# Softmax hand-offs among VectorE, ScalarE and TensorE: finer-grained row maxima, exponentials and probability transposes

A Trainium2 kernel in raw Bass, reviewed for correctness before it was run.

## The reference

~~~python
import numpy as np
import jax
import jax.numpy as jnp
def _softmax(x, axis=-1):
    return jax.nn.softmax(x, axis=axis)
def _gelu(x):
    return jax.nn.gelu(x, approximate=True)
def _silu(x):
    return jax.nn.silu(x)
def _sigmoid(x):
    return jax.nn.sigmoid(x)
def _layernorm(x, axis=-1, eps=1e-05):
    m = jnp.mean(x, axis=axis, keepdims=True)
    v = jnp.var(x, axis=axis, keepdims=True)
    return (x - m) / jnp.sqrt(v + eps)
def _scatter_add(tgt, idx, src, axis=0):
    return tgt.at[idx].add(src)
def _segment_sum(src, seg, n):
    return jax.ops.segment_sum(src, seg, n)
kernel_name = 'mk_flamingo_gated_d1_seqx_r8_3669c9'
def setup_inputs(seed: int=0):
    np.random.seed(seed)
    _w = jnp.asarray
    def _rec_inputs():
        import jax
        import jax.numpy as jnp
        _rk = jax.random.key(seed)
        x = 7.22e-05 + 1 * jax.random.normal(jax.random.fold_in(_rk, 1), (32, 128, 128), jnp.float32)
        _lenS = 128 - jax.random.randint(jax.random.fold_in(_rk, 7), (32,), 0, max(1, 128 // 4) + 1, jnp.int32)
        _lenS2 = 120 - jax.random.randint(jax.random.fold_in(_rk, 8), (32,), 0, max(1, 120 // 4) + 1, jnp.int32)
        _ctx_1024P = jax.random.normal(jax.random.fold_in(_rk, 11), (32, 16, 128), jnp.float32)
        _ctx_1024c = jax.random.dirichlet(jax.random.fold_in(_rk, 511), 0.3 * jnp.ones((16,), jnp.float32), (32, 120))
        _ctx_1024t = jnp.einsum('bsk,bkd->bsd', _ctx_1024c, _ctx_1024P)
        _ctx_1024t = _ctx_1024t * jax.lax.rsqrt(jnp.mean(jnp.square(_ctx_1024t)) + 1e-12) * 0.953939
        ctx_1024 = 4.13588e-05 + 0.999923 * (_ctx_1024t + 0.3 * jax.random.normal(jax.random.fold_in(_rk, 611), (32, 120, 128), jnp.float32))
        _validS = jnp.arange(128)[None, :] < _lenS[:, None]
        _validS2 = jnp.arange(120)[None, :] < _lenS2[:, None]
        _causal = jnp.tril(jnp.ones((128, 128), dtype=bool))
        mask_SxS2_ik0 = jnp.where(jnp.broadcast_to(_validS2[0:1, :], (128, 120)), 0, 1).astype(jnp.int32)
        _g = jax.random.normal(jax.random.fold_in(_rk, 9001), (2, 1), jnp.float32)
        _g = jnp.sign(_g) * jnp.maximum(jnp.abs(_g), 1.0) + (_g == 0) * 1.0
        g_xattn = _g[0]
        g_ffn = _g[1]
        return (x, ctx_1024, mask_SxS2_ik0, g_xattn, g_ffn)
    x, ctx_1024, mask_SxS2_ik0, g_xattn, g_ffn = _rec_inputs()
    def _L0_xattn_setup():
        import jax, jax.numpy as jnp
        import numpy as np
        D_MODEL = 128
        N_HEADS = 16
        D_K = D_MODEL // N_HEADS
        B, L = (4, 256)
        key = jax.random.key(seed)
        ks = jax.random.split(key, 12)
        s_in = 1.0 / np.sqrt(D_MODEL)
        inp = {'Q': jax.random.normal(ks[0], (B, L, D_MODEL), jnp.float32), 'K': jax.random.normal(ks[1], (B, L, D_MODEL), jnp.float32), 'V': jax.random.normal(ks[2], (B, L, D_MODEL), jnp.float32), 'attn_mask': jnp.tril(jnp.ones((L, L), jnp.int32)), 'Wq': jax.random.normal(ks[3], (D_MODEL, D_MODEL), jnp.float32) * s_in, 'bq': jnp.zeros((D_MODEL,), jnp.float32), 'Wk': jax.random.normal(ks[4], (D_MODEL, D_MODEL), jnp.float32) * s_in, 'bk': jnp.zeros((D_MODEL,), jnp.float32), 'Wv': jax.random.normal(ks[5], (D_MODEL, D_MODEL), jnp.float32) * s_in, 'bv': jnp.zeros((D_MODEL,), jnp.float32), 'Wo': jax.random.normal(ks[6], (D_MODEL, D_MODEL), jnp.float32) * s_in, 'bo': jnp.zeros((D_MODEL,), jnp.float32)}
        return inp
    _L0_xattn_all = _L0_xattn_setup()
    _L0_xattn_in = {k: v for k, v in _L0_xattn_all.items() if k in ('Wq', 'bq', 'Wk', 'bk', 'Wv', 'bv', 'Wo', 'bo')}
    del _L0_xattn_all
    def _L0_ffn_setup():
        import jax, jax.numpy as jnp
        import numpy as np
        D_MODEL = 128
        D_FF = 512
        N_EXPERTS = 8
        TOP_K = 2
        S, B = (256, 4)
        key = jax.random.key(seed)
        ks = jax.random.split(key, 7)
        sc_in = 1.0 / np.sqrt(D_MODEL)
        sc_ff = 1.0 / np.sqrt(D_FF)
        return {'x': jax.random.normal(ks[0], (S, B, D_MODEL), dtype=jnp.float32), 'gate_w': jax.random.uniform(ks[1], (D_MODEL, N_EXPERTS), jnp.float32, -sc_in, sc_in), 'gate_b': jnp.zeros((N_EXPERTS,), jnp.float32), 'w1': jax.random.uniform(ks[2], (N_EXPERTS, D_MODEL, D_FF), jnp.float32, -sc_in, sc_in), 'b1': jax.random.uniform(ks[3], (N_EXPERTS, D_FF), jnp.float32, -sc_in, sc_in), 'w2': jax.random.uniform(ks[4], (N_EXPERTS, D_FF, D_MODEL), jnp.float32, -sc_ff, sc_ff), 'b2': jax.random.uniform(ks[5], (N_EXPERTS, D_MODEL), jnp.float32, -sc_ff, sc_ff)}
    _L0_ffn_all = _L0_ffn_setup()
    _L0_ffn_in = {k: v for k, v in _L0_ffn_all.items() if k in ('gate_w', 'gate_b', 'w1', 'b1', 'w2', 'b2')}
    del _L0_ffn_all
    return {'x': x, 'ctx_1024': ctx_1024, 'mask_SxS2_ik0': mask_SxS2_ik0, 'g_xattn': g_xattn, 'g_ffn': g_ffn, 'L0_xattn_Wq': _L0_xattn_in['Wq'], 'L0_xattn_bq': _L0_xattn_in['bq'], 'L0_xattn_Wk': _L0_xattn_in['Wk'], 'L0_xattn_bk': _L0_xattn_in['bk'], 'L0_xattn_Wv': _L0_xattn_in['Wv'], 'L0_xattn_bv': _L0_xattn_in['bv'], 'L0_xattn_Wo': _L0_xattn_in['Wo'], 'L0_xattn_bo': _L0_xattn_in['bo'], 'L0_ffn_gate_w': _L0_ffn_in['gate_w'], 'L0_ffn_gate_b': _L0_ffn_in['gate_b'], 'L0_ffn_w1': _L0_ffn_in['w1'], 'L0_ffn_b1': _L0_ffn_in['b1'], 'L0_ffn_w2': _L0_ffn_in['w2'], 'L0_ffn_b2': _L0_ffn_in['b2']}
def reference(x, ctx_1024, mask_SxS2_ik0, g_xattn, g_ffn, L0_xattn_Wq, L0_xattn_bq, L0_xattn_Wk, L0_xattn_bk, L0_xattn_Wv, L0_xattn_bv, L0_xattn_Wo, L0_xattn_bo, L0_ffn_gate_w, L0_ffn_gate_b, L0_ffn_w1, L0_ffn_b1, L0_ffn_w2, L0_ffn_b2):
    import jax
    import jax.numpy as jnp
    def _L0_xattn_ref(Q, K, V, Wq, bq, Wk, bk, Wv, bv, Wo, bo, attn_mask):
        import jax, jax.numpy as jnp
        import numpy as np
        D_MODEL = 128
        N_HEADS = 16
        D_K = D_MODEL // N_HEADS
        B, L = (4, 256)
        Bq, Lq, D = Q.shape
        Lk = K.shape[1]
        q = (Q @ Wq.T + bq).reshape(Bq, Lq, N_HEADS, D_K).transpose(0, 2, 1, 3)
        k = (K @ Wk.T + bk).reshape(Bq, Lk, N_HEADS, D_K).transpose(0, 2, 1, 3)
        v = (V @ Wv.T + bv).reshape(Bq, Lk, N_HEADS, D_K).transpose(0, 2, 1, 3)
        scores = jnp.einsum('bhqd,bhkd->bhqk', q, k) / jnp.sqrt(jnp.float32(D_K))
        mask = attn_mask[None, None, :, :]
        scores = jnp.where(mask == 0, jnp.float32(-jnp.inf), scores)
        attn = jax.nn.softmax(scores, axis=-1)
        out = jnp.einsum('bhqk,bhkd->bhqd', attn, v)
        out = out.transpose(0, 2, 1, 3).reshape(Bq, Lq, D)
        return out @ Wo.T + bo
    def _L0_ffn_ref(x, gate_w, gate_b, w1, b1, w2, b2):
        import jax, jax.numpy as jnp
        import numpy as np
        D_MODEL = 128
        D_FF = 512
        N_EXPERTS = 8
        TOP_K = 2
        S, B = (256, 4)
        s, b, d = x.shape
        T = s * b
        x_flat = x.reshape(T, d)
        scores = x_flat @ gate_w + gate_b
        topk_vals, topk_idx = jax.lax.top_k(scores, TOP_K)
        topk_probs = jax.nn.softmax(topk_vals, axis=-1)
        tok = jnp.arange(T)[:, None]
        combine_w = jnp.zeros((T, N_EXPERTS), x.dtype).at[tok, topk_idx].add(topk_probs)
        h = jax.nn.relu(jnp.einsum('td,edf->etf', x_flat, w1) + b1[:, None, :])
        y = jnp.einsum('etf,efd->etd', h, w2) + b2[:, None, :]
        out = jnp.einsum('te,etd->td', combine_w, y)
        return out.reshape(s, b, d)
    x = x + jnp.tanh(g_xattn[0]) * _L0_xattn_ref(_layernorm(x, axis=-1), ctx_1024, ctx_1024, L0_xattn_Wq, L0_xattn_bq, L0_xattn_Wk, L0_xattn_bk, L0_xattn_Wv, L0_xattn_bv, L0_xattn_Wo, L0_xattn_bo, mask_SxS2_ik0)
    x = x + jnp.tanh(g_ffn[0]) * _L0_ffn_ref(_layernorm(x, axis=-1), L0_ffn_gate_w, L0_ffn_gate_b, L0_ffn_w1, L0_ffn_b1, L0_ffn_w2, L0_ffn_b2)
    return x
_drawn_inputs = setup_inputs
def setup_inputs(seed=0):
    import zlib
    import numpy as np
    out = dict(_drawn_inputs(seed))
    spreads = {'L0_xattn_bq': (0.0, 0.279),
     'L0_xattn_bk': (0.0, 0.8),
     'L0_xattn_bv': (0.0, 0.1),
     'L0_xattn_bo': (0.0, 0.1),
     'L0_ffn_gate_b': (0.0, 0.1)}
    factors = {'L0_ffn_b1': 4.807, 'L0_ffn_b2': 3.967}
    for name, (base, spread) in spreads.items():
        noise = np.random.default_rng([zlib.crc32(name.encode()), seed]).standard_normal(out[name].shape)
        drawn = base * np.exp(spread * noise) if base else spread * noise
        out[name] = jnp.asarray(drawn.astype(out[name].dtype))
    for name, factor in factors.items():
        out[name] = (out[name] * factor).astype(out[name].dtype)
    return out
~~~

## The kernel before

This version passed the check below.

Parts that the change does not touch are left out, as marked.

~~~python
from contextlib import ExitStack
import concourse.bass as bass
from concourse import mybir
F32 = mybir.dt.float32
F32R = mybir.dt.float32r
BF16 = mybir.dt.bfloat16
I32 = mybir.dt.int32
U32 = mybir.dt.uint32
ALU = mybir.AluOpType
ACT = mybir.ActivationFunctionType
AX_X = mybir.AxisListType.X
B, LQ, D = 32, 128, 128
LK = 120
NH, DK = 16, 8
NE, FF = 8, 512
NC = FF // 128
GB = 4
NG = B // GB
HG = 4
NHG = NH // HG
NP = GB * NHG
TOK = GB * LQ
KEYS = GB * LK
EPS = 1e-5
MASKED = -float(2 ** 100)
QUAD = 32
NR = GB * NG + 6
EXTRAS = {0: (("V", 0), ("C", 1)), 1: (("K", 1), ("PROJ", -1)),
          2: (("Z", 1), ("Q", 1)), 3: (("Z2", -1), ("GATE", -1))}
FIRST = ("C", "K", "Z", "Q", "V")
SB = (5, 1, 2)
NB = len(SB)
SB0 = [sum(SB[:b]) for b in range(NB)]
LAST = [SB0[b] + SB[b] for b in range(NB)]
TS = 256
TH = TS // 128
FULL = [(2 * n * TOK - NE * (TS - 1)) // TS for n in LAST[:-1]]
HS = 128
SINGLES = NE + 1
PAIRED = ((2 * NG * TOK + NE * (HS - 1)) // HS - SINGLES + 1) // 2
NTB = [n - b for n, b in zip(FULL + [PAIRED], [0] + FULL)] + [SINGLES]
UNIT = [TS] * NB + [HS]
NPH = len(NTB)
NTM = max(NTB)
CAP = NG * TOK
NJ = CAP // TS
ROWS = NE * CAP + NE * TS
W_B1 = FF + NC * D
W_B2 = W_B1 + NC
WROW = W_B2 + D
NW = 6
NZ = 6
ROUTE_1, ROUTE = 4, 17
R_COUNT = 10
R_POS = 13
NTAB = 12
ZW, Z_TOK, Z_EXP = D + 4, D, D + 1
NYO = 10
NDP = NYO + 6
TRASH = 2 + NDP * TS
UB = GB // 2
NU = B // UB
NYG = 6
NPT = 8
ZROW = 8 * ZW
NIT = 48
LEAD = TH + 1
OPENING = ((-2, (0, 1)), (-1, (2,)))
CA = NC // TH
PAIRS = 4
DRAIN_PAIRS = {32: 4, 33: 3, 34: 2, 35: 3, 36: 2, 37: 2}
NEVER = 10 ** 6
def tile_order():
# ... lines 74 to 76 left out
    for i in range(pairs):
        order.append((NB - 1, i))
        if i % run == run - 1:
            two = range(single, min(single + 2, SINGLES))
            order += [(NB, c) for c in two]
            single += len(two)
    return order + [(NB, c) for c in range(single, SINGLES)]
TILES = tile_order()
NT = len(TILES)
def halves(n):
    return UNIT[TILES[n][0]] // HS
HALF = [(n, r) for n in range(NT) for r in range(halves(n))]
NH2 = len(HALF)
HALF0 = [HALF.index((n, 0)) for n in range(NT)] + [NH2]
SUBS = 2 * (NH2 + TH)
def round_plan():
    subs, k, j = {}, B, 0
    while j < SUBS and k < NR:
        n = 2 * DRAIN_PAIRS.get(k, PAIRS)
        subs[k] = list(range(j, min(j + n, SUBS)))
        j, k = j + n, k + 1
    return subs
PLAN = round_plan()
OPEN = B - 1
ROUND_OF = {j: k for k, js in PLAN.items() for j in js}
PLANNED = len(ROUND_OF)
BEHIND = {1 + n: key for n, key in enumerate([(0, 4)] + [(1, part) for part in range(5)])}
BEHIND.update({PLANNED // 2 + n: key for n, key in enumerate([(2, part) for part in range(5)] + [(3, part) for part in range(4)])})
BESIDE = {n: (NG - 3, 4 + n) for n in range(GB)}
BESIDE.update({6 + n: (NG - 2, n) for n in range(2 * GB)})
BESIDE.update({16 + n: (NG - 1, n) for n in range(2 * GB)})
ROOT_AT = 6
FIRST_SUB = min(PLAN, default=B)
LAST_U = min(NHG * (FIRST_SUB - 1) + 1, NHG * B - 1)
STEPS = [o[0] for o in OPENING] + list(range(SUBS // 2))
STEP = {i: m for m, i in enumerate(STEPS)}
def rows_in(i):
    if i < 0:
        return dict(OPENING)[i]
    return (i + LEAD,) if i + LEAD < NH2 else ()
def rows_out(i):
    return i - TH if i >= TH else None
def chunks(i):
    n, r = HALF[i]
    each = NC // halves(n)
    return range(r * each, (r + 1) * each)
ZT_THROUGH = [sum(1 for i in STEPS[:m + 1] if rows_in(i)) for m in range(len(STEPS))]
YO_THROUGH = [sum(1 for i in STEPS[:m + 1] if rows_out(i) is not None) for m in range(len(STEPS))]
H_THROUGH = [sum(len(chunks(i)) for i in range(a + 1)) for a in range(NH2)]
def send_plan():
    plan, sent = {}, 0
    for i in range(NH2 + TH):
        most = (i % 4 == 1) if i in BESIDE else 1 if i <= max(BESIDE) else 1 + (i % 3 == 0)
        made = max(i - TH + 1, 0)
        n = made - sent if i == NH2 + TH - 1 else min(most, made - sent)
        plan[i] = list(range(sent + TH, sent + TH + n))
        sent += n
    return plan
SEND = send_plan()
STEP_OF_ROWS = {q: m for m, i in enumerate(STEPS) for q in rows_in(i)}
def late_u(a):
    return a % 2 == 0
def in_u(n):
    return n % 2 == 1 and n <= LAST_U
def prior_t(n):
    return max([m for m in range(max(n - 3, 0), n) if in_u(m) == in_u(n)], default=-1)
def entries_of(k):
    G, p = divmod(k, GB)
    found = []
    for one in EXTRAS[p]:
        F = G + one[1] if one else -1
        if one and (0 < F if one[0] in FIRST else 0 <= F) and F < NG:
            found.append((one[0], F))
        else:
            found.append(None)
    if p == 1 and not found[0] and 0 <= G - 2 < NG:
        found[0] = ("RANK", G - 2)
    return found
def riding(F):
    return ("RANK", F) not in ENTRY
def entry_order():
    order = [(name, 0) for name in FIRST]
    for k in range(NR):
        order += [key for key in entries_of(k) if key]
    return {key: n for n, key in enumerate(order)}
ENTRY = entry_order()
def rank_with(k):
    G, p = divmod(k + 1, GB)
    return G - 2 if p == 1 and 0 <= G - 2 < NG and riding(G - 2) else None
def at(group, per_group, k):
    return group * per_group + k
def wait(eng, sem, value):
    if value > 0:
        eng.wait_ge(sem, value)
def build(nc, x, ctx, mask, g_x, g_f, wq, bq, wk, bk, wv, bv, wo, bo, gate_w, gate_b, w1, b1, w2, b2,
          ident, sel, iota, hmask, out):
    with ExitStack() as es:
        def sb(name, shape, dt=F32):
            return es.enter_context(nc.sbuf_tensor(name, shape, dt))
        def ps(name):
            return es.enter_context(nc.psum_tensor(name, [128, 512], F32))
        def sem(name):
            return es.enter_context(nc.semaphore(name))
        zs = nc.dram_tensor("zs", [ROWS, ZW], F32, kind="Internal").ap()
        res = nc.dram_tensor("res", [TRASH + 2 * B * LQ, D], F32, kind="Internal").ap()
        wpk = nc.dram_tensor("wpk", [NE, 128, WROW], F32, kind="Internal").ap()
        b2d = nc.dram_tensor("b2d", [NE, D], F32, kind="Internal").ap()
        X = sb("X", [128, B, D])
        ctx_sb = sb("ctx_sb", [LK, B, D])
        I = sb("I", [128, 128])
        I_q = sb("I_q", [128, QUAD], BF16)
        iota_sb = sb("iota_sb", [128, NE])
        it_i = sb("it_i", [128, NIT], I32)
        it = sb("it", [128, NIT])
        tok_i = sb("tok_i", [128, B], I32)
        tokf = sb("tokf", [128, B])
        tri_i = sb("tri_i", [128, 128], I32)
# ... lines 194 to 200 left out
        upto = sb("upto", [128, NE, NE])
        hm = sb("hm", [128, HG])
        mb_q = sb("mb_q", [128, NHG, LK], BF16)
        mask_i = sb("mask_i", [128, NHG, LK], I32)
        mtmp = sb("mtmp", [128, 4])
        gx = sb("gx", [128, 1])
# ... lines 207 to 236 left out
        Q = sb("Q", [128, 2, TOK])
        Kb = sb("Kb", [128, 2, HG, KEYS])
        Kt = sb("Kt", [128, KEYS])
        Vm = sb("Vm", [LK, 2, GB * HG, NHG * (32 + DK)])
        oneV = sb("oneV", [LK, NHG, 32])
        nmax = sb("nmax", [128, 4, HG])
        P = sb("P", [128, 4, HG, LK])
        PT = sb("PT", [LK, NPT, HG * LQ])
        orec = sb("orec", [128, LQ])
        OT = sb("OT", [128, 2, TOK])
# ... lines 247 to 260 left out
        CU = sb("CU", [128, B + 1, NE], F32R)
# ... lines 262 to 285 left out
        H = sb("H", [128, 2, NC, TS])
# ... lines 287 to 292 left out
        spare = sb("spare", [128, 1])
        Sb = [ps(f"S{g}") for g in range(NHG)]
        Tb = ps("T")
        Eb = ps("E")
        Ob = ps("O")
        Ub = ps("U")
        in_begin = sem("in_begin")
        in_id = sem("in_id")
        in_first = sem("in_first")
        in_mask = sem("in_mask")
        in_wv = sem("in_wv")
        in_const = sem("in_const")
        in_x = [sem(f"in_x{r}") for r in range(2)]
        in_ctx = [sem(f"in_ctx{r}") for r in range(3)]
        b2t_done = sem("b2t_done")
        b2d_done = sem("b2d_done")
        wpk_done = sem("wpk_done")
        zs_clear = sem("zs_clear")
        out_done = sem("out_done")
        prep_dve = sem("prep_dve")
        prep_pool = sem("prep_pool")
        tanh_done = sem("tanh_done")
        const_done = sem("const_done")
        bvo_ready = sem("bvo_ready")
        e_ready = sem("e_ready")
        e_free = sem("e_free")
        s_ready = sem("s_ready")
        s_free = sem("s_free")
        ln1_step = sem("ln1_step")
        rstd1_done = sem("rstd1_done")
        z1_done = sem("z1_done")
        max_done = sem("max_done")
        t_ready = sem("t_ready")
        pt_act = sem("pt_act")
        pt_dve = sem("pt_dve")
        pv_done = sem("pv_done")
        kb_done = sem("kb_done")
        kb_first = sem("kb_first")
        o_free = sem("o_free")
        orec_done = sem("orec_done")
        xb_done = sem("xb_done")
        ln2_step = sem("ln2_step")
        rstd2_done = sem("rstd2_done")
        z2_done = sem("z2_done")
        b2p_ready = sem("b2p_ready")
        route_step = sem("route_step")
        rank_read = sem("rank_read")
        ediff_done = sem("ediff_done")
        pw_step = sem("pw_step")
        table_step = sem("table_step")
        tot_read = sem("tot_read")
        used_step = sem("used_step")
        scat = [sem(f"scat{r}") for r in range(2)]
        w_in = [sem(f"w_in{r}") for r in range(NW)]
        z_in = [sem(f"z_in{r}") for r in range(NZ)]
        zt_done = sem("zt_done")
        u_ready = sem("u_ready")
        h_done = sem("h_done")
        y_ready = sem("y_ready")
        yo_done = sem("yo_done")
        dsum_done = sem("dsum_done")
        y_out = [sem(f"y_out{r}") for r in range(NYO)]
        yg_in = [sem(f"yg_in{r}") for r in range(NYG)]
# ... lines 356 to 359 left out
        N_FIRST = 16 * 5
        N_MASK = 16 * NHG * NHG
        N_CONST = 16 * 9
        N_WPK = 16 * (NE + 3)
        X_PARTS = ((GB, 2 * GB), (2 * GB, B))
        C_PARTS = ((0, GB), (GB, 2 * GB), (2 * GB, B))
# ... lines 366 to 369 left out
        def bank(*key):
            return Sb[ENTRY[key]] if ENTRY[key] < NHG else Eb
        def ranked(eng, F):
            if riding(F):
                eng.wait_ge(rank_read, sum(1 for f in range(F + 1) if riding(f)))
            else:
                freed(eng, "RANK", F)
        def ready(eng, *key):
# ... lines 378 to 380 left out
        def copied(eng, n):
            if n >= 0 and n % NHG >= 2:
                eng.wait_ge(pt_act, 2 * (n // NHG) + n % NHG - 1)
            elif n >= 0:
                eng.wait_ge(pt_dve, 2 * (n // NHG) + n % NHG + 1)
        def t_bank(n):
            return Ub if in_u(n) else Tb
        def u_bank(a):
            return Tb if late_u(a) else Ub
        def y_bank(m):
            return Sb[m % 2]
        def sent(r, n):
            return 16 * sum(halves(m) for m in range(r, n, NYO))
        def stored(eng):
            for r in range(NYO):
# ... lines 396 to 400 left out
        def h_part(q):
            return slice(q % 2 * HS, q % 2 * HS + HS)
        def unit_x(u):
            return X[:, u * UB:(u + 1) * UB, :]
        @block.sync
        def _(sp):
# ... lines 407 to 420 left out
            for dst, src in ((wo_sb[:], wo), (bv_sb[:], bv), (wg_sb[:], gate_w), (b2_sb[:], b2)):
                sp.dma_start(dst, src).then_inc(in_const, 16)
            for r, (b0, b1_) in enumerate(X_PARTS):
                sp.dma_start(X[:, b0:b1_, :], x[b0:b1_].rearrange("b q d -> q b d")).then_inc(in_x[r], 16)
                c0, c1 = C_PARTS[r + 1]
# ... lines 426 to 440 left out
            def load_w(n):
                ph, i = TILES[n]
                wait(sp, yo_done, HALF0[max(n - NW + 1, 0)])
                if i == 0:
                    table_ready(sp, ph)
# ... lines 446 to 469 left out
            for n in range(NT):
                ahead = FULL[-1] if ROUND_OF.get(2 * HALF0[n + 1] - 1, NEVER) <= GB * (NG + 1) + 1 else NT
                while z_next < min(n + NZ, ahead) or w_next < min(n + NW, ahead):
                    if z_next < min(n + NZ, ahead):
# ... lines 474 to 487 left out
        def _(pe):
            mm = nc.tensor.matmul
            def entry(*key):
                if ENTRY[key] >= len(FIRST):
                    pe.wait_ge(e_free, ENTRY[key])
                return bank(*key)
# ... lines 494 to 499 left out
            def c_entry(G):
                a = entry("C", G)
                pe.wait_ge(in_ctx[min(G, 2)], 16)
                for i in range(GB):
                    last = nc.tensor.transpose(a[:, i * LK:(i + 1) * LK], ctx_sb[:, G * GB + i, :], I[0:LK, 0:LK])
                last.then_inc(e_ready, 1)
            def k_entry(G):
                a = entry("K", G)
                freed(pe, "C", G)
                mm(a[:, 0:KEYS], wk_sb[:].rearrange("p g r -> p (g r)"), cT[:], start=True, stop=True).then_inc(e_ready, 1)
            def q_entry(G):
                a = entry("Q", G)
                freed(pe, "Z", G)
                mm(a[:], wq_sb[:].rearrange("p g r -> p (g r)"), z1T[:], start=True, stop=True).then_inc(e_ready, 1)
            def v_entry(G):
                a = entry("V", G)
                freed(pe, "C", G)
                for i in range(GB):
                    last = mm(a[0:LK, i * D:(i + 1) * D], cT[:, i * LK:(i + 1) * LK], wv_sb[:], start=True, stop=True)
                last.then_inc(e_ready, 1)
            def add_masks(k):
                if k == 0:
                    for name in FIRST[0:NHG]:
                        freed(pe, name, 0)
                else:
                    pe.wait_ge(s_free, NHG * k)
                for g in range(NHG):
                    for r in range(NHG):
                        rows, c = slice(QUAD * r, QUAD * r + QUAD), QUAD * ((r + g) % NHG)
                        mm(Sb[g][c:c + QUAD, 0:HG * LK].rearrange("p (j k) -> p j k", j=HG), I_q[rows, :],
                           mb_q[rows, g, :].unsqueeze(1).broadcast_to((QUAD, HG, LK)), start=True, stop=False,
                           tile_position=(QUAD * r, c))
            def scores(k):
                G, i = divmod(k, GB)
                if i == 0:
                    freed(pe, "Q", G)
                    pe.wait_ge(kb_done, G + 1)
                    pe.wait_ge(kb_first, 1)
                for g in range(NHG):
                    r = slice(32 * g, 32 * g + 32)
                    mm(Sb[g][:, 0:HG * LK].rearrange("p (j k) -> p j k", j=HG), Q[r, G % 2, i * LQ:(i + 1) * LQ],
                       Kb[r, G % 2, :, i * LK:(i + 1) * LK], start=False, stop=True,
                       tile_position=(32 * g, 0)).then_inc(s_ready, 1)
            def transposes(n):
                pe.wait_ge(s_free, n + 1)
                copied(pe, prior_t(n))
                for j in range(HG):
                    last = nc.tensor.transpose(t_bank(n)[0:LK, j * LQ:(j + 1) * LQ], P[:, n % 4, j, :], I[:])
                last.then_inc(t_ready, 1)
            def values(k):
                G, i = divmod(k, GB)
                copied(pe, NHG * k + 1)
                copied(pe, NHG * k + NHG - 1)
                if i == 0:
                    freed(pe, "V", G)
                pe.wait_ge(o_free, k + 1)
                for g in range(NHG):
                    for j in range(HG):
                        mm(Ob[32 * j:32 * j + 32, 0:LQ], Vm[:, G % 2, i * HG + j, 32 * g:32 * g + 32],
                           PT[:, (NHG * k + g) % NPT, j * LQ:(j + 1) * LQ],
                           start=(g == 0), stop=(g == NHG - 1), tile_position=(0, 32 * j))
            def sums(k):
                for g in range(NHG):
                    for j in range(HG):
                        last = mm(Ob[32 * j:32 * j + 32, LQ:2 * LQ], oneV[:, g, :],
                                  PT[:, (NHG * k + g) % NPT, j * LQ:(j + 1) * LQ],
                                  start=(g == 0), stop=(g == NHG - 1), tile_position=(0, 32 * j))
                F = rank_with(k)
                if F is not None:
                    last = ranks(F, Ob[:, 2 * LQ:512])
                last.then_inc(pv_done, 1)
            def proj_entry(G):
                a = entry("PROJ", G)
                pe.wait_ge(o_free, at(G, GB, GB) + 1)
                for i in range(GB):
                    last = mm(a[:, i * D:(i + 1) * D], OT[:, G % 2, i * LQ:(i + 1) * LQ], wo_sb[:], start=True, stop=True)
                last.then_inc(e_ready, 1)
            def z2_entry(F):
# ... lines 578 to 582 left out
            def gate_entry(F):
                a = entry("GATE", F)
                freed(pe, "Z2", F)
                for i in range(GB):
                    last = mm(a[:, i * NE:(i + 1) * NE], z2T[:, i * LQ:(i + 1) * LQ], wg_sb[:], start=True, stop=True)
                last.then_inc(e_ready, 1)
            def ranks(F, a):
                c0 = F * GB
                pe.wait_ge(route_step, at(F, ROUTE, R_COUNT))
                mm(a[:, 0:GB * NE], tri[:], Mh[:].rearrange("p i e -> p (i e)"), start=True, stop=False)
                last = mm(a[:, 0:GB * NE], ones[:], CU[:, c0:c0 + GB, :].rearrange("p i e -> p (i e)"), start=False,
                          stop=True)
                if F + 1 in LAST:
                    last = mm(a[:, GB * NE:(GB + 1) * NE], ones[:], CU[:, c0 + GB, :], start=True, stop=True)
                return last
            def rank_entry(F):
# ... lines 599 to 602 left out
            def first_product(a):
# ... lines 604 to 608 left out
                elif late_u(a):
                    copied(pe, NHG * B - 1)
                else:
                    copied(pe, LAST_U)
                rows = zT[:, a // 2 % 2, :] if halves(n) == TH else zt_part(a)
                w = halves(n) * HS
                for c, h in enumerate(chunks(a)):
                    last = mm(u_bank(a)[:, c * w:(c + 1) * w], wbuf[:, n % NW, h * 128:(h + 1) * 128],
                              rows, start=True, stop=True)
                last.then_inc(u_ready, 1)
            def y_step(i):
                m = STEP[i]
                y = y_bank(m)
                if m >= 2:
                    wait(pe, yo_done, YO_THROUGH[m - 2])
                    wait(pe, zt_done, ZT_THROUGH[m - 2])
                else:
                    pe.wait_ge(s_free, NHG * (B - 1) + m + 1)
                q = rows_out(i)
                if q is not None:
# ... lines 629 to 633 left out
                for q in rows_in(i):
                    n, h = HALF[q]
                    c0 = 3 if i != OPENING[0][0] else 2 + q % 2
                    pe.wait_ge(z_in[n % NZ], 16 * (n // NZ + 1))
                    last = nc.tensor.transpose(y[:, c0 * 128:(c0 + 1) * 128], zin[:, n % NZ, h, 0:D], I[:])
# ... lines 639 to 646 left out
            def round_(k):
# ... lines 648 to 655 left out
                for g in range(NHG):
                    pair(ks[2 * g:2 * g + 2])
                    if k < B:
                        transposes(NHG * k + g)
                    if g == 1 and second:
                        entries[second[0]](second[1])
                if k == 0:
                    pe.wait_ge(prep_dve, 15)
                    pe.wait_ge(b2t_done, 1)
                    mm(Ob[:, 0:D], bvb[:], wo_sb[:], start=True, stop=True).then_inc(bvo_ready, 1)
                if new:
                    add_masks(k + 1)
                    scores(k + 1)
                if k == OPEN:
                    for i, _ in OPENING:
                        y_step(i)
            pe.wait_ge(in_id, 16)
            c_entry(0)
            pe.wait_ge(in_first, N_FIRST)
            k_entry(0)
            z_entry(0)
            q_entry(0)
            pe.wait_ge(prep_dve, 4)
            add_masks(0)
            scores(0)
            pe.wait_ge(in_wv, 16)
            v_entry(0)
            pe.wait_ge(in_const, N_CONST)
            nc.tensor.transpose(Ob[0:NE, D:2 * D], b2_sb[:], I[:]).then_inc(b2p_ready, 1)
            for k in range(NR):
                round_(k)
            pair(range(PLANNED, SUBS))
        @block.scalar
        def _(act):
            def exps(n):
                act.wait_ge(max_done, n + 1)
                wait(act, t_ready, n - 3)
                a = Sb[n % NHG]
                for j in range(HG):
                    ins = nc.scalar.activation(P[:, n % 4, j, :], a[:, j * LK:(j + 1) * LK], ACT.Exp,
                                               bias=nmax[:, n % 4, j:j + 1])
                ins.then_inc(s_free, 1)
            def copy_pt(n):
                act.wait_ge(t_ready, n + 1)
                wait(act, pv_done, n // NHG - 1)
                nc.scalar.copy(PT[:, n % NPT, :], t_bank(n)[0:LK, :]).then_inc(pt_act, 1)
            def evict(name, G):
                key = (name, G)
                a = bank(*key)
                if name == "Z":
                    ready(act, *key)
                    nc.scalar.copy(z1T[:], a[:]).then_inc(e_free, 1)
                elif name == "V":
                    ready(act, *key)
                    if G == 0:
                        act.wait_ge(const_done, 3)
                    nc.scalar.copy(Vm[:, G % 2, :, :].rearrange("p b (g c) -> p (b g) c", g=NHG)[:, :, 0:DK],
                                   a[0:LK, :].rearrange("p (h d) -> p h d", d=DK)).then_inc(e_free, 1)
                elif name == "C":
                    ready(act, *key)
                    nc.scalar.copy(cT[:], a[:, 0:KEYS]).then_inc(e_free, 1)
                elif name == "K":
                    ready(act, *key)
                    wait(act, kb_done, G)
                    nc.scalar.activation(Kt[:], a[:, 0:KEYS], ACT.Identity, bias=bkn[:, 0:1]).then_inc(e_free, 1)
                elif name == "Z2":
                    ready(act, *key)
                    nc.scalar.copy(z2T[:], a[:]).then_inc(e_free, 1)
                elif name == "Q":
                    ready(act, *key)
                    nc.scalar.activation(Q[:, G % 2, :], a[:], ACT.Identity, bias=bqn[:, 0:1]).then_inc(e_free, 1)
            def hidden(a):
                n = HALF[a][0]
                act.wait_ge(u_ready, a + 1)
                q = (HALF0[n + 1] - 1 if halves(n) == TH else a) - 2 * TH
                if q >= 0:
                    act.wait_ge(y_ready, STEP[q + TH] + 1)
                w = halves(n) * HS
                for c, h in enumerate(chunks(a)):
                    half = H[:, a // 2 % 2, h, :] if halves(n) == TH else H[:, a // 2 % 2, h, h_part(a)]
                    nc.scalar.activation(half, u_bank(a)[:, c * w:(c + 1) * w], ACT.Relu,
                                         bias=wbuf[:, n % NW, W_B1 + h:W_B1 + h + 1]).then_inc(h_done, 1)
            def pair(keys):
                for j in keys:
                    if j % 2 == 0 and j // 2 < NH2:
                        hidden(j // 2)
            def round_(k):
# ... lines 743 to 752 left out
                if k == 0:
                    evict("V", 0)
                    act.wait_ge(in_const, N_CONST)
                    nc.scalar.activation(tx[:], gx[:], ACT.Tanh).then_inc(tanh_done, 1)
                    nc.scalar.activation(tf[:], gf[:], ACT.Tanh).then_inc(tanh_done, 1)
                    act.wait_ge(b2p_ready, 1)
                    nc.scalar.copy(b2t[:], Ob[0:NE, D:2 * D]).then_inc(b2t_done, 1)
                if k < B:
# ... lines 761 to 770 left out
                pair(ks[6:7])
                if p == 0 and 0 <= G - 2 < NG:
                    act.wait_ge(route_step, at(G - 2, ROUTE, ROUTE_1))
                    nc.scalar.activation(ediff[:], diff[:], ACT.Exp).then_inc(ediff_done, 1)
            evict("C", 0)
            act.wait_ge(prep_dve, 3)
            evict("K", 0)
            evict("Z", 0)
# ... lines 779 to 782 left out
            for u in range(NU):
                act.wait_ge(yg_in[u % NYG], 16 * (u // NYG + 1))
                for i in range(u * UB, (u + 1) * UB):
                    G, r = divmod(i, GB)
# ... lines 787 to 790 left out
        def _(pool):
# ... lines 792 to 795 left out
            def normalise(dst, G, mv, r, done, r_done, batches=range(GB)):
# ... lines 797 to 800 left out
                if batches[-1] == GB - 1:
                    ins.then_inc(done, 1)
            def masked_keys(G, heads):
                if heads[0] == 0:
                    freed(pool, "K", G)
                    if G >= 2:
                        pool.wait_ge(s_ready, NP * (G - 1))
                for j in heads:
                    ins = nc.gpsimd.tensor_scalar(Kb[:, G % 2, j, :], Kt[:], hm[:, j:j + 1], None, ALU.mult)
                if heads[-1] == HG - 1:
                    ins.then_inc(kb_done, 1)
            def residual_base(G):
# ... lines 813 to 867 left out
            def round_(k):
                G, p = divmod(k, GB)
                if p == 0 and k < B:
                    if G >= 1:
                        ready(pool, "Z", G)
# ... lines 873 to 878 left out
                    half(G - 3, 4)
                elif p == 1 and k < B:
                    behind_sums(k)
                    half(G - 3, 5)
# ... lines 883 to 885 left out
                    half(G - 3, 7)
                elif p == 2 and k < B:
                    rows(G - 1)
                    keys(G + 1, 2)
                elif p == 3 and k < B:
                    keys(G + 1, 3)
                    behind_sums(k)
# ... lines 893 to 895 left out
                    if G + 2 < NG:
                        pool.wait_ge(ln1_step, at(G + 2, 2, 2))
                        rstd(mv1[:, G + 2], rstd1[:, G + 2], rstd1_done, G + 2)
                else:
                    if k == B:
                        behind_sums(k)
# ... lines 902 to 921 left out
            nc.gpsimd.memset(Vm[:, 1, :, :], 0.0).then_inc(const_done, 1)
            pool.wait_ge(ln1_step, at(1, 2, 2))
            rstd(mv1[:, 1], rstd1[:, 1], rstd1_done, 1)
            ready(pool, "Z", 0)
            normalise(z1, 1, mv1[:, 1], rstd1[:, 1], z1_done, rstd1_done)
            pool.wait_ge(prep_dve, 15)
            pool.wait_ge(o_free, 1)
            for k in range(B + 1):
                round_(k)
            for i in range(NH2 + TH):
                drain(i)
        @block.vector
        def _(dve):
            v = nc.vector
            def apart():
                v.memset(spare[0:1, :], 0.0)
            def stats(stat, mv, G, step):
                wait(dve, step, at(G, 2, 0))
                for i in range(GB):
                    ins = v.bn_stats(stat[:, i, :], batch_x(G, i))
                ins.then_inc(step, 1)
                dve.wait_ge(step, at(G, 2, 1))
                apart()
                for i in range(GB):
                    ins = v.bn_aggr(mv[:, i, :], stat[:, i, :])
                ins.then_inc(step, 1)
            def row_max(n):
                dve.wait_ge(s_ready, n + 1)
                if n >= 4:
                    dve.wait_ge(s_free, n - 3)
                v.tensor_reduce(nmax[:, n % 4, :], Sb[n % NHG][:, 0:HG * LK].rearrange("p (j k) -> p j k", j=HG),
                                AX_X, ALU.max, negate=True).then_inc(max_done, 1)
            def copy_pt(n):
                dve.wait_ge(t_ready, n + 1)
                wait(dve, pv_done, n // NHG - 1)
                v.tensor_copy(PT[:, n % NPT, :], t_bank(n)[0:LK, :]).then_inc(pt_dve, 1)
            def slots(F, a):
                ins = v.tensor_tensor(pe8[:], a[:, 0:GB * NE].rearrange("p (i e) -> p i e", i=GB),
                                      ebase[:].unsqueeze(1).broadcast_to((128, GB, NE)), ALU.add)
                if F + 1 in LAST:
                    ins = v.tensor_scalar(tot[:], a[:, GB * NE:(GB + 1) * NE],
                                          float(-HS if F + 1 == NG else 1 - TS), None, ALU.add)
                return ins
            def unload(k):
                dve.wait_ge(pv_done, k + 1)
                G, i = divmod(k, GB)
                v.reciprocal(orec[:], Ob[:, LQ:2 * LQ]).then_inc(orec_done, 1)
                F = rank_with(k)
                if F is not None:
                    slots(F, Ob[:, 2 * LQ:512]).then_inc(rank_read, 1)
                dve.wait_ge(orec_done, k + 1)
                if i == 0 and G >= 2:
                    ready(dve, "PROJ", G - 2)
                v.tensor_tensor(OT[:, G % 2, i * LQ:(i + 1) * LQ], Ob[:, 0:LQ], orec[:], ALU.mult).then_inc(o_free, 1)
            def residual(G):
                ready(dve, "PROJ", G)
                dve.wait_ge(xb_done, G + 1)
                v.tensor_tensor(group_x(G), bank("PROJ", G)[:].rearrange("p (i d) -> p i d", i=GB), xb[:],
                                ALU.add).then_inc(e_free, 1)
            def route(F, part):
                count = [(0, 0, ROUTE_1, R_COUNT, R_COUNT, R_POS)[part]]
                def then(ins, needed=True):
                    count[0] += 1
                    ins.then_inc(route_step, 1)
# ... lines 986 to 992 left out
                elif part == 1:
                    freed(dve, "GATE", F)
                    apart()
                    for i in range(GB):
                        ins = v.max(top[:, i, :], gs[:, i, :])
                    then(ins)
                    apart()
# ... lines 1000 to 1020 left out
                elif part == 4:
                    ranked(dve, F)
                    then(v.tensor_tensor(pm[:], hot[:, F, :, :, :], pe8[:].unsqueeze(1).broadcast_to((128, 2, GB, NE)), ALU.mult))
                    then(v.tensor_reduce(posf[:, F, :, :], pm[:], AX_X, ALU.add))
                    dve.wait_ge(z2_done, F + 1)
                    v.tensor_copy(z2[:, F % 2, :, Z_TOK], tokf[:, F * GB:(F + 1) * GB])
                    v.tensor_copy(z2[:, F % 2, :, Z_EXP], idxf[:, :, 0])
                    then(v.tensor_copy(posu[:, F, :, :], posf[:, F, :, :]), False)
                    assert count[0] == R_POS
                else:
                    dve.wait_ge(ediff_done, F + 1)
                    then(v.tensor_scalar(esum[:], ediff[:], 1.0, None, ALU.add))
# ... lines 1033 to 1036 left out
            def table(b, part):
                nt = NTB[b]
                count = [(0, 1, 5, 9, NTAB)[part]]
                def then(ins, needed=True):
                    count[0] += 1
                    ins.then_inc(table_step, 1)
                    if needed:
                        dve.wait_ge(table_step, NTAB * b + count[0])
                if part == 0:
                    if b < NB:
# ... lines 1047 to 1050 left out
                        dve.wait_ge(tot_read, b + 1)
                        then(v.tensor_reduce(all8[:], tcmp[:], AX_X, ALU.add))
                    else:
                        v.scalar_tensor_tensor(odd8[:], all8[:], float(TS), tot[:], ALU.mult, ALU.subtract).then_inc(tot_read, 1)
                        dve.wait_ge(tot_read, NB + 1)
# ... lines 1056 to 1058 left out
                elif part == 1:
                    then(v.tensor_tensor(nt8[:], all8[:], used[:, 0:NE], ALU.subtract), False)
                    then(v.tensor_tensor(g8[:], all8[:], used[:, 1:NE + 1], ALU.subtract))
                    then(v.tensor_tensor(tend[:], upto[:], nt8[:].unsqueeze(1).broadcast_to((128, NE, NE)), ALU.mult))
                    then(v.tensor_reduce(end8[:], tend[:], AX_X, ALU.add))
                    assert count[0] == 5
                elif part == 2:
                    then(v.tensor_tensor(icmp[:, 0:nt, :], end8[:].unsqueeze(1).broadcast_to((128, nt, NE)),
                                         it[:, 0:nt].unsqueeze(2).broadcast_to((128, nt, NE)), ALU.is_le))
                    then(v.tensor_tensor(imul[:, 0:nt, :], icmp[:, 0:nt, :], g8[:].unsqueeze(1).broadcast_to((128, nt, NE)),
                                         ALU.mult), False)
                    then(v.tensor_reduce(exf[:, b, 0:nt], icmp[:, 0:nt, :], AX_X, ALU.add))
                    then(v.tensor_reduce(stf[:, 0:nt], imul[:, 0:nt, :], AX_X, ALU.add))
                    assert count[0] == 9
                elif part == 3:
# ... lines 1074 to 1079 left out
                    assert count[0] == NTAB
                else:
                    def kept(ins, n):
                        ins.then_inc(used_step, 1)
# ... lines 1084 to 1136 left out
            done = [0]
            def made(ins, needed=True):
                done[0] += 1
                ins.then_inc(prep_dve, 1)
# ... lines 1141 to 1260 left out
def kernel(x, ctx_1024, mask_SxS2_ik0, g_xattn, g_ffn, L0_xattn_Wq, L0_xattn_bq, L0_xattn_Wk, L0_xattn_bk,
# ... lines 1262 to 1292 left out
    for name, v in arrays.items():
        named[f"in_{name}"] = v
        args.append(nc.dram_tensor(f"in_{name}", v.shape, mybir.dt.from_np(v.dtype), kind="ExternalInput").ap())
    out = nc.dram_tensor("out_0", (B, LQ, D), F32, kind="ExternalOutput").ap()
# ... lines 1297 to 1300 left out
~~~

## The change

The change shortens the softmax chain at both ends of a round. For the first head group of each round, the row maximum is computed in two halves, so ScalarE can start the exponentials of heads 0 and 1 while VectorE reduces heads 2 and 3. For the last head group, a new semaphore `p_most` reports that three of the four heads are done, so TensorE can transpose those while ScalarE finishes the fourth. `MAXES` keeps the `max_done` thresholds in step with the extra increments.

~~~diff
--- before.py
+++ after.py
@@ -159,8 +159,11 @@
     for k in range(NR):
         order += [key for key in entries_of(k) if key]
     return {key: n for n, key in enumerate(order)}
 ENTRY = entry_order()
+def max_parts(n):
+    return (slice(0, 2), slice(2, HG)) if n % NHG == 0 else (slice(0, HG),)
+MAXES = [sum(len(max_parts(m)) for m in range(n)) for n in range(NHG * B)]
 def rank_with(k):
     G, p = divmod(k + 1, GB)
     return G - 2 if p == 1 and 0 <= G - 2 < NG and riding(G - 2) else None
 def at(group, per_group, k):
@@ -321,8 +324,9 @@
         ln1_step = sem("ln1_step")
         rstd1_done = sem("rstd1_done")
         z1_done = sem("z1_done")
         max_done = sem("max_done")
+        p_most = sem("p_most")
         t_ready = sem("t_ready")
         pt_act = sem("pt_act")
         pt_dve = sem("pt_dve")
         pv_done = sem("pv_done")
@@ -540,11 +544,16 @@
                     mm(Sb[g][:, 0:HG * LK].rearrange("p (j k) -> p j k", j=HG), Q[r, G % 2, i * LQ:(i + 1) * LQ],
                        Kb[r, G % 2, :, i * LK:(i + 1) * LK], start=False, stop=True,
                        tile_position=(32 * g, 0)).then_inc(s_ready, 1)
             def transposes(n):
-                pe.wait_ge(s_free, n + 1)
                 copied(pe, prior_t(n))
+                if n % NHG == NHG - 1:
+                    pe.wait_ge(p_most, n // NHG + 1)
+                else:
+                    pe.wait_ge(s_free, n + 1)
                 for j in range(HG):
+                    if n % NHG == NHG - 1 and j == HG - 1:
+                        pe.wait_ge(s_free, n + 1)
                     last = nc.tensor.transpose(t_bank(n)[0:LK, j * LQ:(j + 1) * LQ], P[:, n % 4, j, :], I[:])
                 last.then_inc(t_ready, 1)
             def values(k):
                 G, i = divmod(k, GB)
@@ -687,14 +696,18 @@
             pair(range(PLANNED, SUBS))
         @block.scalar
         def _(act):
             def exps(n):
-                act.wait_ge(max_done, n + 1)
                 wait(act, t_ready, n - 3)
                 a = Sb[n % NHG]
                 for j in range(HG):
+                    for h, heads in enumerate(max_parts(n)):
+                        if j == heads.start:
+                            act.wait_ge(max_done, MAXES[n] + h + 1)
                     ins = nc.scalar.activation(P[:, n % 4, j, :], a[:, j * LK:(j + 1) * LK], ACT.Exp,
                                                bias=nmax[:, n % 4, j:j + 1])
+                    if n % NHG == NHG - 1 and j == HG - 2:
+                        ins.then_inc(p_most, 1)
                 ins.then_inc(s_free, 1)
             def copy_pt(n):
                 act.wait_ge(t_ready, n + 1)
                 wait(act, pv_done, n // NHG - 1)
@@ -948,10 +961,12 @@
             def row_max(n):
                 dve.wait_ge(s_ready, n + 1)
                 if n >= 4:
                     dve.wait_ge(s_free, n - 3)
-                v.tensor_reduce(nmax[:, n % 4, :], Sb[n % NHG][:, 0:HG * LK].rearrange("p (j k) -> p j k", j=HG),
-                                AX_X, ALU.max, negate=True).then_inc(max_done, 1)
+                for h, heads in enumerate(max_parts(n)):
+                    v.tensor_reduce(nmax[:, n % 4, heads],
+                                    Sb[n % NHG][:, heads.start * LK:heads.stop * LK].rearrange("p (j k) -> p j k", k=LK),
+                                    AX_X, ALU.max, negate=True).then_inc(max_done, 1)
             def copy_pt(n):
                 dve.wait_ge(t_ready, n + 1)
                 wait(dve, pv_done, n // NHG - 1)
                 v.tensor_copy(PT[:, n % NPT, :], t_bank(n)[0:LK, :]).then_inc(pt_dve, 1)
~~~

## The check

The check is the build for the chip, then a run in the instruction-level simulator with its race detector on. The run must end, and the outputs must be finite and agree with the reference within bounds. The ways it can end:

A. it passes
B. a data race: two accesses to the same memory (SBUF, PSUM or DRAM) that nothing orders, a PSUM bank conflict among them
C. a semaphore race: a wait that different increments can meet, or an increment or clear that is not ordered with a wait and can change what the wait sees
D. deadlock or hang: instructions wait on each other for ever, whether the build finds the cycle, the simulator stops, or the run times out
E. NaN or inf turns up in an output or on the way
F. wrong values: finite, but they differ from the reference by more than the check allows
G. a read of memory that was never written or still holds another tile's data, or an access out of bounds
H. the build refuses the kernel: no space, an operand or instruction that the hardware rules do not allow, or a check of the builder such as low-precision accumulation
I. the chip stops the program with an error

## The review, before the run

**1. Score bank `Sb[0]`, read by two engines at once (least trusted).** Before the change, `exps(n)` opened with `act.wait_ge(max_done, n + 1)`. VectorE had therefore finished its only read of `Sb[n % NHG]` before ScalarE touched the bank.

Now, for n % 4 == 0, `row_max` issues two `tensor_reduce` instructions, over columns 0:240 and 240:480. Each increments `max_done`. ScalarE's j = 0 waits only for `MAXES[n] + 1`, which the first reduce supplies. The wait for `MAXES[n] + 2` comes at j = 2.

Take n = 4: `MAXES[4]` = 5. The exponentials of j = 0 and j = 1 start at `max_done` = 6. The second reduce needs nothing from ScalarE and starts about then too. Nothing orders it against those two activations.

All of them read one bank, 480 fp32 of its 512, on all 128 partitions. The columns are disjoint, but a bank is a single RAM per partition. The Trainium skill's "PSUM — Partial Sum Buffer" says ScalarE and VectorE on the same bank and quadrant collide even when both only read, and even on disjoint columns. This pairing arises in every one of the 32 rounds.

No read here conflicts by bytes, so a detector that needs a write would stay silent. One that applies the bank rule would stop at n = 0. The visible old code keeps to one engine per bank at a time: `copy_pt` and `evict` each drain a whole bank on one engine. PE also waits for `b2t_done` before writing other columns of `Ob`. The old version passing therefore gives no evidence that shared reads are tolerated.

**2. `max_done` counts.** Each round adds 2+1+1+1 = 5. `MAXES` for n = 0, 1, 2, 3, 4 is 0, 2, 3, 4, 5. The waits are 1 and 2, then 3, 4, 5, then 6 and 7. They match the increments, which all come from VectorE in order. No other use of `max_done` is visible.

**3. `nmax`.** The halves write disjoint columns 0:2 and 2:4. Heads 0 and 1 read only the first half, and heads 2 and 3 follow the second wait. Reuse after four groups is held by `dve.wait_ge(s_free, n - 3)`. Safe.

**4. Overwriting a score bank.** PE's `add_masks(k)` waits `s_free` >= 4k. Each `s_free` increment follows j = 3, which itself followed the second reduce. PE is thus ordered after both reduces. Safe.

**5. `p_most`.** It is incremented once per round, at j = 2 of n = 4k+3. The PE wait is `n // NHG + 1` = k+1. ScalarE works in order, so heads 0 to 2 of `P[:, 3]` are written by then. The fourth transpose still waits `s_free` >= n+1. ScalarE's write of head 3 and PE's reads of heads 0 to 2 are disjoint in SBUF. Safe.

**6. Reuse of `P` and the transpose bank.** `wait(act, t_ready, n - 3)` still precedes the first write of a `P` slot, and `t_ready` rises only on the fourth transpose. `copied(pe, prior_t(n))` still precedes any write into `t_bank(n)`. Starting three transposes early meets no reader.

**7. Deadlock.** The second reduce depends on nothing from `exps(n)`. `p_most` depends on nothing from the waiting transpose. Swapping the order of two PE waits adds no cycle, because both were needed already.

**8. Shapes and values.** With `k=LK`, a 240-column slice becomes [128, 2, 120] and writes [128, 2]; the full slice becomes [128, 4, 120]. Each head's maximum is over the same 120 keys, negated as before. The `then_inc` calls for `p_most` (j = 2) and `s_free` (j = 3) land on different instructions. One more semaphore should fit.

The semaphore arithmetic and byte-level ordering close. The open item is the unordered sharing of `Sb[0]` by ScalarE and VectorE, which breaks the bank rule.

Chances: A 38%, B 54%, C 2%, D 2%, E 0.5%, F 1%, G 0.5%, H 1%, I 1%.

Forecast: B

## The result

The version failed with a data race.

~~~text
PsumBankConflict: PSUM bank conflict (core 0): Activation READ(S0) and the earlier DVE READ(S0) both use PSUM bank 0, partitions 0-31, and nothing orders them: the earlier instruction is DVE instruction #47 and engine Activation is only synchronized with DVE instructions through #46. Two engines may not access one 2048-byte PSUM bank within the same 32-partition quadrant at the same time, reads included and whether or not their bytes overlap (here partitions 0-127 on DVE and 0-127 on Activation): the bank is one single-ported RAM per partition and the hardware does not arbitrate. On trn2 the NEFF runs to completion and NRT reports TRAINIUM_NC_ERROR_TYPE_PSUM_COLLISION (NRT_EXEC_COMPLETED_WITH_ERR, code 1004), a colliding read can return corrupted data and a colliding Activation or DVE write is mostly dropped; measured for every pairing of a PE write, an Activation read or write and a DVE read or write in one block, clean across quadrants and across banks. Order the two with a semaphore wait, or put them on different banks. (neuron-cc's scheduler fences such pairs, in a pass concourse does not run; Tile serializes the accesses to each PSUM bank.)
Prior Instruction I-7742 : DVE TensorReduce out=[dt.float32@nmax_set+2:[[16, 128], [1, 2]]] in=[dt.float32@S0_set+240:[[512, 128], [120, 2], [1, 120]]] op=AluOpType.max axis=AxisListType.X negate=True  update:S[max_done]++1
Current Instruction I-5403 : ACT Activation wait:S[max_done]>=1 out=[dt.float32@P_set:[[1920, 128], [1, 120]]] in=[dt.float32@S0_set:[[512, 128], [1, 120]], dt.float32@nmax_set:[[16, 128], [1, 1]], 1, 0] func=ActivationFunctionType.Exp 
~~~

## The repair

A later version passed the same check. Against the failing version:

~~~diff
--- before.py
+++ after.py
@@ -154,21 +154,18 @@
     return found
 def riding(F):
     return ("RANK", F) not in ENTRY
 def entry_order():
     order = [(name, 0) for name in FIRST]
     for k in range(NR):
         order += [key for key in entries_of(k) if key]
     return {key: n for n, key in enumerate(order)}
 ENTRY = entry_order()
-def max_parts(n):
-    return (slice(0, 2), slice(2, HG)) if n % NHG == 0 else (slice(0, HG),)
-MAXES = [sum(len(max_parts(m)) for m in range(n)) for n in range(NHG * B)]
 def rank_with(k):
     G, p = divmod(k + 1, GB)
     return G - 2 if p == 1 and 0 <= G - 2 < NG and riding(G - 2) else None
 def at(group, per_group, k):
     return group * per_group + k
 def wait(eng, sem, value):
     if value > 0:
         eng.wait_ge(sem, value)
 def build(nc, x, ctx, mask, g_x, g_f, wq, bq, wk, bk, wv, bv, wo, bo, gate_w, gate_b, w1, b1, w2, b2,
@@ -691,24 +688,22 @@
             v_entry(0)
             pe.wait_ge(in_const, N_CONST)
             nc.tensor.transpose(Ob[0:NE, D:2 * D], b2_sb[:], I[:]).then_inc(b2p_ready, 1)
             for k in range(NR):
                 round_(k)
             pair(range(PLANNED, SUBS))
         @block.scalar
         def _(act):
             def exps(n):
+                act.wait_ge(max_done, n + 1)
                 wait(act, t_ready, n - 3)
                 a = Sb[n % NHG]
                 for j in range(HG):
-                    for h, heads in enumerate(max_parts(n)):
-                        if j == heads.start:
-                            act.wait_ge(max_done, MAXES[n] + h + 1)
                     ins = nc.scalar.activation(P[:, n % 4, j, :], a[:, j * LK:(j + 1) * LK], ACT.Exp,
                                                bias=nmax[:, n % 4, j:j + 1])
                     if n % NHG == NHG - 1 and j == HG - 2:
                         ins.then_inc(p_most, 1)
                 ins.then_inc(s_free, 1)
             def copy_pt(n):
                 act.wait_ge(t_ready, n + 1)
                 wait(act, pv_done, n // NHG - 1)
                 nc.scalar.copy(PT[:, n % NPT, :], t_bank(n)[0:LK, :]).then_inc(pt_act, 1)
@@ -956,22 +951,20 @@
                 dve.wait_ge(step, at(G, 2, 1))
                 apart()
                 for i in range(GB):
                     ins = v.bn_aggr(mv[:, i, :], stat[:, i, :])
                 ins.then_inc(step, 1)
             def row_max(n):
                 dve.wait_ge(s_ready, n + 1)
                 if n >= 4:
                     dve.wait_ge(s_free, n - 3)
-                for h, heads in enumerate(max_parts(n)):
-                    v.tensor_reduce(nmax[:, n % 4, heads],
-                                    Sb[n % NHG][:, heads.start * LK:heads.stop * LK].rearrange("p (j k) -> p j k", k=LK),
-                                    AX_X, ALU.max, negate=True).then_inc(max_done, 1)
+                v.tensor_reduce(nmax[:, n % 4, :], Sb[n % NHG][:, 0:HG * LK].rearrange("p (j k) -> p j k", j=HG),
+                                AX_X, ALU.max, negate=True).then_inc(max_done, 1)
             def copy_pt(n):
                 dve.wait_ge(t_ready, n + 1)
                 wait(dve, pv_done, n // NHG - 1)
                 v.tensor_copy(PT[:, n % NPT, :], t_bank(n)[0:LK, :]).then_inc(pt_dve, 1)
             def slots(F, a):
                 ins = v.tensor_tensor(pe8[:], a[:, 0:GB * NE].rearrange("p (i e) -> p i e", i=GB),
                                       ebase[:].unsqueeze(1).broadcast_to((128, GB, NE)), ALU.add)
                 if F + 1 in LAST:
                     ins = v.tensor_scalar(tot[:], a[:, GB * NE:(GB + 1) * NE],
~~~

## Which parts matter

Each of these was run through the same check:

- only the part of the repair at lines 700 to 700 (from `wait(act, t_ready, n - 3)`) of the failing version: failed with a data race, as before
- only the part of the repair at lines 703 to 705 (from `for h, heads in enumerate(max_parts(n)):`) of the failing version: read memory that it had not written, or went out of bounds ("RuntimeError: Attempt to read data for sbuf tensor nmax (id: 64) accessed memory that's uninitialized")
- only the part of the repair at lines 965 to 968 (from `for h, heads in enumerate(max_parts(n)):`) of the failing version: deadlocked ("DeadlockException: Deadlock detected! / simulate(): machine quiescent with 23 timeline(s) still parked — deadlock: /   core 0 I-109: parked on SemWait { wait: SyncWait { sync_type: semaphore, id: 147, ant_name: Some("table_step"), wait_mode: sem_ge_imm, wait_value: Some(12), wait_reg: None }, receive_overhead_ns: 0 }")
- the repair without its part at lines 163 to 165 (from `def max_parts(n):`) of the failing version: passed the check
- the repair without its part at lines 700 to 700 (from `wait(act, t_ready, n - 3)`) of the failing version: read memory that it had not written, or went out of bounds ("RuntimeError: Attempt to read data for sbuf tensor nmax (id: 64) accessed memory that's uninitialized")

## Why

**The fault.** `row_max` now issues two reduces for n % 4 == 0:

`for h, heads in enumerate(max_parts(n)):`

Both read the same PSUM bank, `Sb[n % NHG]`. `exps` waits for them one at a time:

`if j == heads.start:`
`act.wait_ge(max_done, MAXES[n] + h + 1)`

The first activation of such a group therefore waits only for the first reduce. VectorE may still be reading the other half of the bank when ScalarE starts on it.

**The message, by numbers.** For n = 0, `MAXES[0]` is 0, so the wait at j = 0 is for 1. No other n and h give 1, so the activation with `wait:S[max_done]>=1` is n = 0, j = 0. Its output at the start of `P_set` agrees.

The earlier instruction writes `nmax_set+2` and reads `S0_set+240`. With LK = 120, column 240 is where head 2 begins, so this is the second reduce. It raises `max_done` to 2, a value ScalarE awaits only at j = 2.

The tool says ScalarE is synchronized through DVE instruction #46 and the conflict is with #47. That fits #46 being the first reduce, though the message does not name it. The column ranges 0:120 and 240:480 do not overlap; the bank and partitions do.

By count the same gap recurs at every n divisible by 4, and also covers j = 1. The tool reported only the first.

**The repair.** Three pieces work together.

- The hunk at 965 to 968 restores one reduce over all 480 columns, with one increment per n.
- The hunk at 703 to 705 removes the waits on `MAXES`.
- The hunk at 700 puts back `act.wait_ge(max_done, n + 1)` ahead of all four activations.

After that, VectorE's only read of the bank in that group is complete before ScalarE's first. This is a real ordering and cures the fault. It also gives up the overlap that the split was meant to gain.

The runs of parts agree.

- **Line 700 alone raced as before.** At n = 0 it waits for 1, which the split already met with the first reduce.
- **Removing 703 to 705 alone** left `exps` with no wait on `max_done`, and `nmax` was read unwritten. The repair without line 700 ended the same way.
- **Restoring the single reduce alone** deadlocked. `max_done` then rises by 4 a round, but n = 3 still waits for `MAXES[3] + 1` = 5. The fifth increment belongs to `row_max(4)`, which needs `s_ready` 5 from PE's `scores(1)`. In PE's order `transposes(3)` comes first and waits for `p_most` 1, which `exps(3)` supplies; `add_masks(1)` then needs `s_free` 4 from it too. So ScalarE at `exps(3)` waits for VectorE, VectorE for PE, and PE for ScalarE. The printed line of that deadlock names only a wait on `table_step`, so this cycle is counted from the code shown; parts of the round bodies are left out, so an earlier stop cannot be excluded.
- **Leaving `max_parts` and `MAXES` defined** passed. They are then unused.

The `p_most` hand-off and the reordered waits in `transposes` stay in the passing version. They have nothing to do with the fault.

**Not settled.** Keeping the split but waiting for `MAXES[n] + len(max_parts(n))` before j = 0 should also order the reads; not run.

## On a chip

Yes, it can do harm: the Trainium skill's page "PSUM — Partial Sum Buffer" reports that ScalarE and VectorE reads of one bank and quadrant, disjoint columns included, raise `PSUM_COLLISION` (status 1004) and mostly return wrong data. The tool message names the same error and status for trn2 and says a colliding read can return corrupted data. This kernel was not run on a chip, so how often the two reads would meet in time is not shown.

## The review in hindsight

The review was right, in cause and letter. The deciding step was to set the two waits beside the two increments and ask what the second reduce is ordered against: "Nothing orders it against those two activations." It then judged the pair by bank instead of by columns, and said that a detector applying the bank rule would stop at n = 0, which is where the tool stopped.

Its closing of `p_most`, the transposes and the `max_done` counts also holds: the repaired version keeps the first two and passes, and the message shows a bank conflict, not a miscounted wait.

The 38% left on a pass came from doubt about whether the checker applies the bank rule to two reads, not from anything in the code. The skill page states that reads against reads collide, so the code read with that page already showed a fault.

## What to carry to other kernels

When one instruction on a PSUM bank is split so that another engine can start early, check the bank and the 32-partition quadrants, not just the columns. Two reads from different engines in one bank and quadrant count as a conflict when nothing orders them. Check that the consumer waits for every piece that touches the bank and quadrants it is about to use, or that the pieces still running lie in another bank or other quadrants. Change the number of increments and the wait values together: in the runs above, single parts of such a change gave the same race, an unwritten read or a deadlock.
